# A change to a kernel

A Trainium2 kernel in raw Bass. Each change is traced through the code before it is run; then its result is given, and at the end why.

## The inputs

From the reference program:

~~~python
kernel_name = 'mk_audio_tower_d1_tok_audfeat512_r4_8d91f5'
~~~

The reference program's inputs, by name, type and shape:

~~~text
x: float32 [64, 196, 96]
L0_tok_kv_w: float32 [1152, 96]
L0_tok_kv_g: float32 [1152]
L0_tok_kv_b: float32 [1152]
L0_tok_kv_m: float32 [1152]
L0_tok_kv_v: float32 [1152]
L0_tok_q_w: float32 [384, 96]
L0_tok_q_g: float32 [384]
L0_tok_q_b: float32 [384]
L0_tok_q_m: float32 [384]
L0_tok_q_v: float32 [384]
L0_tok_proj_w: float32 [128, 768]
L0_tok_proj_g: float32 [128]
L0_tok_proj_b: float32 [128]
L0_tok_proj_m: float32 [128]
L0_tok_proj_v: float32 [128]
L0_tok_attention_biases: float32 [12, 196]
L0_tok_bias_idxs: int32 [49, 196]
L0_attn_W_Q: float32 [128, 128]
L0_attn_W_K: float32 [128, 128]
L0_attn_W_V: float32 [128, 128]
L0_attn_W_G: float32 [128, 128]
L0_attn_W_O: float32 [128, 128]
L0_attn_gn_weight: float32 [128]
L0_attn_gn_bias: float32 [128]
L0_ffn_gate_w: float32 [128, 16]
L0_ffn_w1: float32 [16, 128, 512]
L0_ffn_b1: float32 [16, 512]
L0_ffn_w2: float32 [16, 512, 128]
L0_ffn_b2: float32 [16, 128]
L0_ffn_sw1: float32 [128, 512]
L0_ffn_sb1: float32 [512]
L0_ffn_sw2: float32 [512, 128]
L0_ffn_sb2: float32 [128]
~~~

## The kernel

This version passes the check below. Parts that the changes do not touch are left out, as marked.

~~~python
import math
from contextlib import ExitStack
import numpy as np
import concourse.bass as bass
from concourse import mybir
F32 = mybir.dt.float32
BF16 = mybir.dt.bfloat16
I32 = mybir.dt.int32
ALU = mybir.AluOpType
ACT = mybir.ActivationFunctionType
AX = mybir.AxisListType
ds = bass.ds
B, RES, STRIDE = 64, 14, 2
N = RES * RES
NQ = (RES // STRIDE) ** 2
C = 96
CA = C + 1
H, KD, VD = 12, 32, 64
DH = H * VD
NOFF = N
HALF = N // 2
ROWS = H * NQ
CH = 5
CR = -(-ROWS // CH)
D = 128
T2 = 2 * NQ
NP = B // 2
T = B * NQ
EPS = 1e-5
RH, RD = 8, 16
TG = 4
NG = NP // TG
GT = TG * T2
E = 16
HID = 512
HC = HID // 128
CAP = T // E
TH = CAP // 2
EC = 8
ROW = D + E
SA, SB_ = -(-CAP // 16), 16
SLOTS = SA * SB_
RING = 4
EG = 8
def chunk_rows(c):
    return min(CR, ROWS - c * CR)
def build(nc, d, out):
    with ExitStack() as ctx:
        tok_scope = ExitStack()
        scope = [ctx]
        def sb(name, shape, dt=F32):
            return scope[0].enter_context(nc.sbuf_tensor(name, shape, dt))
        def sem(name):
            return ctx.enter_context(nc.semaphore(name))
        bank = [ctx.enter_context(nc.psum_tensor(f"bank{k}", [128, 512], F32)) for k in range(8)]
        s_bank, t_bank, m_bank = bank[0:3], bank[3:5], bank[5:8]
        prob_rows = nc.dram_tensor("prob_rows", [T, ROW], F32).ap()
        list_d = nc.dram_tensor("list_scratch", [E, SLOTS], F32).ap()
        bias_d = nc.dram_tensor("bias_scratch", [3, H, NQ * N], F32).ap()
        ident = sb("ident", [128, 128])
# ... lines 61 to 69 left out
        before = sb("before", [128, 128])
# ... lines 71 to 88 left out
        v_aug = sb("v_aug", [CA, H, VD + 1])
# ... lines 90 to 98 left out
        x_n = [sb(f"x_n{p}", [HALF, 4, CA]) for p in range(2)]
# ... lines 100 to 102 left out
        p_t = sb("p_t", [HALF, 2, ROWS])
        px_t = sb("px_t", [CA, H, T2])
# ... lines 105 to 107 left out
        o_a = sb("o_a", [T2, DH])
# ... lines 109 to 208 left out
        t_ready, pt_copied = sem("t_ready"), sem("pt_copied")
        px_ready, px_copied = sem("px_ready"), sem("px_copied")
        o_ready, o_read, o_rec_done = sem("o_ready"), sem("o_read"), sem("o_rec_done")
        u_ready, a_ready = sem("u_ready"), sem("a_ready")
        at_ready, at_copied = sem("at_ready"), sem("at_copied")
        h_ready, h_copied = sem("h_ready"), sem("h_copied")
        dve_waited, pool_waited = sem("dve_waited"), sem("pool_waited")
        idx_flat = d["idx"].rearrange("q k -> (q k)")
        W7 = 7 * N
        def row_of_h(g):
            return h_all[:, g, :]
        with nc.Block() as block:
            @block.sync
            def _(sp):
# ... lines 223 to 231 left out
                sp.dma_start(par_v[:], d["par_v"].partition_broadcast(128)).then_inc(wts_in, 16)
                sp.dma_start(ident[:], d["ident"]).then_inc(wts_in, 16)
                def load_x(i, p):
                    sp.dma_start(x_t[p][0:C, :], d["x_t"][:, ds(i * 2 * N, 2 * N)]).then_inc(x_in[p], 16)
                    sp.dma_start(x_n[p][:, :, 0:C],
                                 d["x"][ds(i * 2, 2)].rearrange("b (s p) c -> p (b s) c", s=2)).then_inc(x_in[p], 16)
                load_x(0, 0)
# ... lines 239 to 255 left out
                             (before, "before"), (iota_slot, "iota_slot"), (tok_col, "tok_col"), (tile_num, "tile_num"), (diag, "diag")):
# ... lines 257 to 259 left out
                with sp.Fori(1, NP // 2) as j:
                    for p in range(2):
                        sp.wait_ge(o_ready, 2 * (2 * j + p) - 2)
                        load_x(2 * j + p, p)
                sp.wait_ge(h_copied, NP)
# ... lines 265 to 267 left out
                def load_expert(e, p):
                    sp.dma_start(w1[p][:], d["w1"][ds(e, 1)].rearrange("e d h -> (e d) h")).then_inc(ew_in[p], 16)
                    sp.dma_start(w2[p][:], d["w2"][ds(e, 1)].rearrange("e k c n -> (e k) c n")).then_inc(ew_in[p], 16)
                    sp.dma_start(b1[p][:], d["b1"][ds(e, 1)].rearrange("e k c -> (e k) c")).then_inc(ew_in[p], 16)
                    sp.dma_start(b2[p][:], d["b2"][ds(e, 1)].rearrange("e n -> (e n)").partition_broadcast(TH)).then_inc(ew_in[p], 16)
# ... lines 273 to 289 left out
            def _(pool):
                for p in range(2):
                    if p:
                        pool.wait_ge(ones_set, 2 * p)
                    nc.gpsimd.memset(x_t[p][C:CA, :], 1.0).then_inc(ones_set, 1)
                    pool.wait_ge(ones_set, 2 * p + 1)
                    nc.gpsimd.memset(x_n[p][:, :, C:CA], 1.0).then_inc(ones_set, 1)
                pool.wait_ge(h_copied, NP)
                pool.wait_ge(wts2_in, WTS2)
                def decay_b(g, u, first=False):
                    k = TG * g + u
                    pool.wait_ge(sb_copied, k + 1)
                    if not (first and u < 2):
                        pool.wait_ge(pv_ready, k - 1)
                    nc.gpsimd.tensor_tensor(sc[u % 2][:, RH // 2:RH, :], sc_tmp[:], decay[:, RH // 2:RH, :], ALU.mult).then_inc(sb_done, 1)
                def squares(g):
                    pool.wait_ge(c_ready, g + 1)
                    nc.gpsimd.tensor_tensor(ret_sq[:], ret_c[:], ret_c[:], ALU.mult).then_inc(sq_ready, 1)
                def gate_input(g):
                    pool.wait_ge(gn_ready, g + 1)
                    nc.gpsimd.tensor_tensor(ret_n[:], ret_n[:], gn_w[:].unsqueeze(1).to_broadcast([T2, TG, D]), ALU.mult).then_inc(pool_step, 1)
                    pool.wait_ge(pool_step, 2 * g + 1)
                    nc.gpsimd.tensor_tensor(ret_n[:], ret_n[:], gn_b[:].unsqueeze(1).to_broadcast([T2, TG, D]), ALU.add).then_inc(pool_step, 1)
                    pool.wait_ge(pool_step, 2 * g + 2)
                    zg = gate_all[:, ds(TG * g, TG), :]
                    nc.gpsimd.tensor_tensor(zg, ret_n[:], zg, ALU.add).then_inc(z_done, 1)
# ... lines 316 to 330 left out
                def gather(e, p):
                    nc.gpsimd.tensor_copy(idx2[p][:, 0:1], idx_all[:, ds(e, 1)])
                    nc.gpsimd.tensor_copy(idx2[p][:, 1:2], idx_all[:, ds(e + E, 1)]).then_inc(idx_copied, 1)
                    pool.wait_ge(idx_copied, e + 1)
                    pool.sem_inc(pool_waited, 1)
                    for s in range(2):
                        nc.gpsimd.indirect_dma_start(out=tok[p][s][:], out_offset=None, in_=prob_rows,
                                                     in_offset=bass.IndirectOffsetOnAxis(ap=idx2[p][:, s:s + 1], axis=0)).then_inc(tok_in[p], 16)
# ... lines 339 to 344 left out
                def before_scattered(e):
                    if not (isinstance(e, int) and e == 0):
                        pool.wait_ge(scattered, 32 * e)
                def scatter(e, p):
                    pool.wait_ge(y_done, 2 * e + 2)
                    pool.sem_inc(pool_waited, 1)
                    for s in range(2):
                        nc.gpsimd.indirect_dma_start(out=out, out_offset=bass.IndirectOffsetOnAxis(ap=idx2[p][:, s:s + 1], axis=0),
                                                     in_=y[p][s][:], in_offset=None, compute_op=ALU.add).then_inc(scattered, 16)
                def step_expert(e, p):
                    before_scattered(e)
                    gather(e + RING - 1, (p - 1) % RING)
                    scatter(e, p)
# ... lines 358 to 360 left out
                    for p in range(RING):
                        step_expert(RING * j + p, p)
                step_expert(E - RING, 0)
                for p in range(1, RING):
                    before_scattered(E - RING + p)
                    scatter(E - RING + p, p)
            @block.scalar
            def _(act):
                for k in range(7):
                    if k >= 2:
                        act.wait_ge(bias_stored[k % 2], 48 * (k // 2))
                    for n in range(4):
                        act.wait_ge(bias_mm, 4 * k + n + 1)
                        last = nc.scalar.mul(bias_out[:, k % 2, n * 343:(n + 1) * 343], s_bank[n % 2][0:96, 0:343], -1.0)
                        last.then_inc(bank_read, 1)
                    act.wait_ge(bank_read, 4 * (k + 1))
                    act.sem_inc(bias_copied, 1)
                    if k == 1:
                        act.wait_ge(set_dve, 2)
                        nc.scalar.activation(s_qk[:, 0, :], s_qk[:, 0, :], ACT.Sqrt).then_inc(set_act, 1)
                        nc.scalar.activation(s_v[:, 0, :], s_v[:, 0, :], ACT.Sqrt).then_inc(set_act, 1)
                def exps(k, kp):
                    for c in range(CH):
                        m = chunk_rows(c)
                        act.wait_ge(ttr_done, CH * k + c + 1)
                        nc.scalar.activation(probs[0:m, kp, c, :], probs[0:m, kp, c, :], ACT.Exp,
                                             bias=neg_max[0:m, kp, c:c + 1], scale=-1.0).then_inc(exp_done, 1)
                def copy_px(k, b, f0):
                    for a in range(2):
                        act.wait_ge(px_ready, 2 * k + a + 1)
                        nc.scalar.copy(px_t[:, a * 6:(a + 1) * 6, b * NQ:(b + 1) * NQ],
                                       m_bank[(f0 + a) % 3][0:CA, 0:6 * NQ].rearrange("p (h q) -> p h q", h=6)).then_inc(px_copied, 1)
                def copy_at(i):
                    for a in range(2):
                        act.wait_ge(at_ready, 2 * i + a + 1)
                        nc.scalar.copy(a_t[:, 3 * a:3 * a + 3, :],
                                       m_bank[1 + a][:, 0:3 * T2].rearrange("p (c t) -> p c t", c=3)).then_inc(at_copied, 1)
                def relu(i):
                    act.wait_ge(o_read, 2 * i + 2)
                    nc.scalar.activation(o_u[:], o_sb[:], ACT.Relu, bias=three[:, 0:1]).then_inc(u_ready, 1)
                def body(i, first=False, last=False):
                    exps(2 * i + 1, 1)
                    if not first:
                        relu(i - 1)
                    copy_px(2 * i, 0, 0)
                    if not last:
                        exps(2 * i + 2, 0)
                    copy_px(2 * i + 1, 1, 2)
                    if not first:
                        copy_at(i - 1)
                exps(0, 0)
                body(0, first=True)
                with act.Fori(1, NP - 1) as i:
                    body(i)
                body(NP - 1, last=True)
                relu(NP - 1)
                copy_at(NP - 1)
                act.wait_ge(h_copied, NP)
                def root_ln(n):
                    act.wait_ge(var_ready, n + 1)
                    nc.scalar.activation(rstd[:], rstd[:], ACT.Sqrt).then_inc(std_ready, 1)
                def scores_b(g, u, first=False):
                    k = TG * g + u
                    act.wait_ge(sb_ready, k + 1)
                    if not (first and u < 1):
                        act.wait_ge(sb_done, k)
                    nc.scalar.copy(sc_tmp[:], bank[6][0:T2, 0:GT].rearrange("p (h t) -> p h t", h=TG)).then_inc(sb_copied, 1)
                def copy_lt(g):
                    act.wait_ge(lt_ready, g + 1)
                    nc.scalar.copy(ln_t[:], bank[0][:, 0:GT]).then_inc(lt_copied, 1)
                def copy_k(g):
                    act.wait_ge(k_ready, g + 1)
                    nc.scalar.copy(k_t[:], bank[2][:, 0:GT]).then_inc(k_copied, 1)
                def copy_vg(g):
                    for a in range(2):
                        act.wait_ge(vg_ready, 2 * g + a + 1)
                        vg = bank[3 + a][0:T2, :].rearrange("p (u v) -> p u v", u=2)
                        nc.scalar.copy(v_sb[:, 2 * a:2 * a + 2, :], vg[:, :, 0:D])
                        nc.scalar.copy(gate_all[:, ds(TG * g + 2 * a, 2), :], vg[:, :, D:2 * D]).then_inc(vg_copied, 1)
                def copy_ret(g, first=False):
                    act.wait_ge(pv_ready, TG * g + TG)
                    if not first:
                        act.wait_ge(c_ready, g)
                    nc.scalar.copy(ret[:], bank[7][0:T2, :].rearrange("p (h r) -> p h r", r=RD)).then_inc(ret_copied, 1)
                def root_gn(g):
                    act.wait_ge(gvar_ready, g + 1)
                    nc.scalar.activation(gstd[:], gstd[:], ACT.Sqrt).then_inc(gstd_ready, 1)
# ... lines 448 to 471 left out
                def silu(g, p):
                    act.wait_ge(z_done, g + 1)
                    nc.scalar.activation(z[p][:], gate_all[:, ds(TG * g, TG), :], ACT.Silu).then_inc(zs_ready, 1)
                def copy_zt(g, p, first=False):
                    act.wait_ge(zt_ready, g + 1)
                    if not first:
                        act.wait_ge(wo_ready, g - 1)
                    nc.scalar.copy(z_t[p][:], bank[0][:, 0:GT]).then_inc(zt_copied, 1)
# ... lines 480 to 492 left out
                def copy_hnt(g, p, first=False):
                    act.wait_ge(hnt_ready, g + 1)
                    if not first:
                        act.wait_ge(lg_ready, g - 1)
                    nc.scalar.copy(hn_g[p][:], bank[2 * p][:, 0:GT]).then_inc(hng_copied, 1)
                    nc.scalar.copy(hn_t[:, ds(GT * g, GT)], bank[2 * p][:, 0:GT]).then_inc(hnt_copied, 1)
                def take_logits(g, p):
                    act.wait_ge(lg_ready, g + 1)
                    nc.scalar.copy(logit[:, ds(TG * g, TG), :], bank[1 + 2 * p][0:T2, 0:TG * E].rearrange("p (u e) -> p u e", u=TG)).then_inc(lg_done, 1)
# ... lines 502 to 511 left out
                def gelu_shared(g, p, first=False):
                    for c in range(HC):
                        act.wait_ge(sh_ready, HC * g + c + 1)
                        if c == 0 and not first:
                            act.wait_ge(shy_ready, g - 1)
                        nc.scalar.activation(hid[p][:, c, :], bank[c][:, 0:GT], ACT.Gelu_apprx_tanh, bias=sb1[:, c:c + 1]).then_inc(sh_gelu, 1)
# ... lines 518 to 522 left out
                def copy_tt(e, p):
                    act.wait_ge(tt_ready, e + 1)
                    nc.scalar.copy(tok_t[p][:], bank[0][:, 0:CAP]).then_inc(tt_copied, 1)
                def gelu_expert(e, p):
                    for c in range(HC):
                        act.wait_ge(eh_ready, 2 * e + c // 2 + 1)
                        nc.scalar.activation(ehid[p % 2][:, c, :], bank[1 + c // 2][:, (c % 2) * CAP:(c % 2 + 1) * CAP], ACT.Gelu_apprx_tanh,
                                             bias=b1[p][:, c:c + 1]).then_inc(eh_gelu, 1)
# ... lines 531 to 540 left out
            def _(dve):
                done = [0]
                def setup(ins):
                    done[0] += 1
                    ins.then_inc(set_dve, 1)
                    return done[0]
                def hot(k):
                    dve.wait_ge(idx_in[k % 2], 16 * (k // 2 + 1))
                    if k >= 2:
                        dve.wait_ge(bias_mm, 4 * (k - 1))
                    nc.vector.tensor_scalar(onehot[k % 2][:, 0, :], idx_f[:, k % 2, :], iota_off[:, 0:1], None, ALU.is_equal)
                    nc.vector.tensor_scalar(onehot[k % 2][:, 1, :], idx_f[:, k % 2, :], iota_off[:, 1:2], None, ALU.is_equal).then_inc(hot_made, 1)
# ... lines 553 to 581 left out
                hot(5)
                setup(nc.vector.tensor_tensor(v_aug[0:C, :, 0:VD], v_w[:].rearrange("c (h e) -> c h e", h=H),
                                              s_v[0:C, 0, 0:DH].rearrange("c (h e) -> c h e", h=H), ALU.mult))
                setup(nc.vector.tensor_copy(v_aug[C:CA, :, 0:VD], s_v[C:CA, 1, 0:DH].rearrange("c (h e) -> c h e", h=H)))
                setup(nc.vector.memset(v_aug[0:C, :, VD:VD + 1], 0.0))
                setup(nc.vector.memset(v_aug[C:CA, :, VD:VD + 1], 1.0))
                setup(nc.vector.tensor_tensor(proj[:], proj[:], s_v[:, 0, DH:DH + D].unsqueeze(1).to_broadcast([128, DH // 128, D]), ALU.mult))
                dve.wait_ge(set_dve, done[0])
# ... lines 590 to 593 left out
                for n in range(3):
                    dve.wait_ge(mat_ready, n + 1)
                    nc.vector.tensor_copy(qk_mat[:, 4 * n:4 * n + 4, :], m_bank[n][0:CA, 0:4 * CA].rearrange("p (h c) -> p h c", h=4)).then_inc(mat_copied, 1)
                def add_bias(k, kp, first=False, chunks=range(CH)):
                    if not first and 0 in chunks:
                        dve.wait_ge(t_ready, 3 * k - 3)
                    for c in chunks:
# ... lines 601 to 609 left out
                def copy_pt(k, kk, t):
                    if True:
                        w = chunk_cols(t)
                        dve.wait_ge(t_ready, 3 * k + t + 1)
                        nc.vector.tensor_copy(p_t[:, :, 2 * CR * t:2 * CR * t + w],
                                              t_bank[(3 * kk + t) % 2][0:HALF, 0:4 * CR].rearrange("p (s r) -> p s r", s=2)[:, :, 0:w]).then_inc(pt_copied, 1)
                def copy_g(i, g):
                    if True:
                        dve.wait_ge(g_ready, 3 * i + g + 1)
                        nc.vector.tensor_copy(g_t[:, :, 4 * g * NQ:4 * (g + 1) * NQ].rearrange("p b (h q) -> p h b q", h=4),
                                              m_bank[g][0:CA, 0:4 * T2].rearrange("p (h b q) -> p h b q", h=4, b=2)).then_inc(g_copied, 1)
                def take_o(i, first=False):
                    for a in range(2):
                        o = m_bank[a][0:T2, 0:6 * (VD + 1)].rearrange("p (h e) -> p h e", h=6)
                        dve.wait_ge(o_ready, 2 * i + a + 1)
                        nc.vector.reciprocal(o_rec[:, a, :], o[:, :, VD]).then_inc(o_rec_done, 1)
                        dve.wait_ge(o_rec_done, 2 * i + a + 1)
                        if a == 0 and not first:
                            dve.wait_ge(a_ready, i)
                        nc.vector.tensor_tensor(o_sb[:, a * 6 * VD:(a + 1) * 6 * VD].rearrange("p (h e) -> p h e", h=6),
                                                o[:, :, 0:VD], o_rec[:, a, :].unsqueeze(2).to_broadcast([T2, 6, VD]), ALU.mult).then_inc(o_read, 1)
                def take_h(i):
                    dve.wait_ge(h_ready, i + 1)
                    nc.vector.tensor_tensor(row_of_h(i), m_bank[2][0:T2, 0:D], s_v[0:T2, 1, DH:DH + D], ALU.add).then_inc(h_copied, 1)
                def hard_swish(i, first=False):
                    dve.wait_ge(u_ready, i + 1)
                    if not first:
                        dve.wait_ge(at_ready, 2 * i)
                    nc.vector.scalar_tensor_tensor(out=o_a[:], in0=o_u[:], scalar=6.0, in1=o_sb[:], op0=ALU.min, op1=ALU.mult).then_inc(a_ready, 1)
                def body(i, first=False, second=False, last=False):
                    add_bias(2 * i + 1, 1, first=first)
                    copy_pt(2 * i, 0, 0)
                    copy_pt(2 * i, 0, 1)
                    if not last:
                        copy_g(i + 1, 0)
                    copy_pt(2 * i, 0, 2)
                    if not last:
                        copy_g(i + 1, 1)
                        copy_g(i + 1, 2)
                    for t in range(2):
                        copy_pt(2 * i + 1, 1, t)
                    if not last:
                        add_bias(2 * i + 2, 0, chunks=range(0, 2))
                    copy_pt(2 * i + 1, 1, 2)
                    if not last:
                        add_bias(2 * i + 2, 0, chunks=range(2, CH))
                    if not first:
                        hard_swish(i - 1, first=second)
                    take_o(i, first=first)
                    if not first:
                        take_h(i - 1)
# ... lines 661 to 679 left out
                def moments(g):
                    for u in range(TG):
                        nc.vector.bn_stats(stats[:, u, :], h_all[:, ds(TG * g + u, 1), :].rearrange("p a c -> p (a c)")).then_inc(ln_step, 1)
                    dve.wait_ge(ln_step, LN1 * g + TG)
                    dve.sem_inc(dve_waited, 1)
                    for u in range(TG):
                        nc.vector.bn_aggr(mean_var[:, u, :], stats[:, u, :]).then_inc(ln_step, 1)
                    dve.wait_ge(ln_step, LN1 * g + 2 * TG)
                    nc.vector.tensor_scalar_add(rstd[:], mean_var[:, :, 1], EPS).then_inc(var_ready, 1)
                def normalise(g, first=False):
                    dve.wait_ge(std_ready, g + 1)
                    nc.vector.reciprocal(rstd[:], rstd[:]).then_inc(ln_step, 1)
                    dve.wait_ge(ln_step, LN1 * g + LN1)
                    if not first:
                        dve.wait_ge(lt_ready, g)
                    for u in range(TG):
                        ins = nc.vector.tensor_scalar(ln[:, u, :], h_all[:, ds(TG * g + u, 1), :].rearrange("p a c -> p (a c)"),
                                                      mean_var[:, u, 0:1], rstd[:, u:u + 1], ALU.subtract, ALU.mult)
                    ins.then_inc(ln_ready, 1)
                def group_norm_a(g):
                    dve.wait_ge(ret_copied, g + 1)
                    nc.vector.tensor_reduce(gmean[:], ret[:], AX.X, ALU.add).then_inc(gn_step, 1)
                    dve.wait_ge(gn_step, GN1 * g + 1)
                    nc.vector.tensor_scalar(gmean[:], gmean[:], 1.0 / RD, None, ALU.mult).then_inc(gn_step, 1)
                    dve.wait_ge(gn_step, GN1 * g + 2)
                    nc.vector.tensor_tensor(ret_c[:], ret[:], gmean[:].unsqueeze(2).to_broadcast([T2, TG * RH, RD]), ALU.subtract).then_inc(c_ready, 1)
                def group_norm_b(g):
                    dve.wait_ge(sq_ready, g + 1)
                    nc.vector.tensor_reduce(gstd[:], ret_sq[:], AX.X, ALU.add).then_inc(gn_step, 1)
                    dve.wait_ge(gn_step, GN1 * g + 3)
                    nc.vector.tensor_scalar(gstd[:], gstd[:], 1.0 / RD, EPS, ALU.mult, ALU.add).then_inc(gvar_ready, 1)
                def group_norm_c(g, first=False):
                    dve.wait_ge(gstd_ready, g + 1)
                    nc.vector.reciprocal(gstd[:], gstd[:]).then_inc(gn_step, 1)
                    dve.wait_ge(gn_step, GN1 * g + 4)
                    if not first:
                        dve.wait_ge(z_done, g)
                    nc.vector.tensor_tensor(ret_n[:].rearrange("p u (h r) -> p (u h) r", h=RH), ret_c[:],
                                            gstd[:].unsqueeze(2).to_broadcast([T2, TG * RH, RD]), ALU.mult).then_inc(gn_ready, 1)
                def spread_q(g, u, first=False):
                    k = TG * g + u
                    if u == 0:
                        dve.wait_ge(q_ready, g + 1)
                    if not (first and u < 2):
                        dve.wait_ge(sb_ready, k - 1)
                    nc.vector.tensor_tensor(q_heads[u % 2][:], bank[1][:, u * T2:(u + 1) * T2].unsqueeze(1).to_broadcast([D, RH, T2]),
                                            head_mask[:].unsqueeze(2).to_broadcast([D, RH, T2]), ALU.mult).then_inc(qm_made, 1)
                def decay_a(g, u, first=False):
                    k = TG * g + u
                    dve.wait_ge(sa_ready, k + 1)
                    if not (first and u < 2):
                        dve.wait_ge(pv_ready, k - 1)
                    nc.vector.tensor_tensor(sc[u % 2][:, 0:RH // 2, :], bank[5][0:T2, 0:GT].rearrange("p (h t) -> p h t", h=TG),
                                            decay[:, 0:RH // 2, :], ALU.mult).then_inc(sa_done, 1)
# ... lines 734 to 764 left out
                STAT = 2 * TG
                def residual(g, p):
                    dve.wait_ge(wo_ready, g + 1)
                    hg = h_all[:, ds(TG * g, TG), :]
                    nc.vector.tensor_tensor(hg, bank[1 + 2 * p][0:T2, :].rearrange("p (u c) -> p u c", u=TG), hg, ALU.add).then_inc(h2_done, 1)
                def moments2(g):
                    dve.wait_ge(h2_done, g + 1)
                    dve.sem_inc(dve_waited, 1)
                    for u in range(TG):
                        nc.vector.bn_stats(stats2[:, u, :], h_all[:, ds(TG * g + u, 1), :].rearrange("p a c -> p (a c)")).then_inc(stat_step, 1)
                    dve.wait_ge(stat_step, STAT * g + TG)
                    dve.sem_inc(dve_waited, 1)
                    for u in range(TG):
                        nc.vector.bn_aggr(mean_var2[:, u, :], stats2[:, u, :]).then_inc(stat_step, 1)
                    dve.wait_ge(stat_step, STAT * g + 2 * TG)
                    nc.vector.tensor_copy(mean_all[:, ds(TG * g, TG)], mean_var2[:, :, 0])
                    nc.vector.tensor_scalar_add(rstd_all[:, ds(TG * g, TG)], mean_var2[:, :, 1], EPS).then_inc(stats_done, 1)
# ... lines 782 to 794 left out
                def second_norm(g, p, first=False):
                    if not first:
                        dve.wait_ge(rows_copied, g - 1)
                        dve.wait_ge(hnt_ready, g - 1)
                    for u in range(TG):
                        ins = nc.vector.tensor_scalar(hn[p][:, u, :], h_all[:, ds(TG * g + u, 1), :].rearrange("p a c -> p (a c)"),
                                                      mean_all[:, ds(TG * g + u, 1)], rstd_all[:, ds(TG * g + u, 1)], ALU.subtract, ALU.mult)
                    ins.then_inc(hn_ready, 1)
# ... lines 803 to 809 left out
                def then(ins):
                    m[0] += 1
                    ins.then_inc(step, 1)
                    dve.wait_ge(step, m[0])
# ... lines 814 to 830 left out
                SEARCH = 5
                def search(q, base):
                    nc.vector.tensor_tensor(cand[:], thr[:], bit[:], ALU.bitwise_or).then_inc(step, 1)
                    dve.wait_ge(step, base + 1)
                    nc.vector.tensor_scalar(above[:], xp[:], cand[:].bitcast(F32), None, ALU.is_ge, ALU.add, accum_out=cnt[:]).then_inc(cnt_ready, 1)
                    dve.wait_ge(tot_ready, q + 1)
                    nc.vector.tensor_scalar(mask[:], bank[6][:, 0:1], CAP - 0.5, -1.0, ALU.is_ge, ALU.mult).then_inc(step, 1)
                    dve.wait_ge(step, base + 2)
                    nc.vector.tensor_tensor(cand[:], mask[:], bit[:], ALU.bitwise_and).then_inc(step, 1)
                    nc.vector.tensor_scalar(bit[:], bit[:], 1, None, ALU.logical_shift_right).then_inc(step, 1)
                    dve.wait_ge(step, base + 4)
                    nc.vector.tensor_tensor(thr[:], thr[:], cand[:], ALU.bitwise_or).then_inc(step, 1)
                    dve.wait_ge(step, base + 5)
                def shared(g, p, base, first=False):
                    for q in range(4):
                        search(4 * g + q, base + SEARCH * q)
                    dve.wait_ge(shy_ready, g + 1)
                    if not first:
                        dve.wait_ge(out_sent[p], 16 * ((g - p) // 2) if isinstance(g, int) else 8 * (g - p))
                    nc.vector.tensor_tensor(out_g[p][:], bank[5 + 2 * p][0:T2, :].rearrange("p (u c) -> p u c", u=TG),
                                            h_all[:, ds(TG * g, TG), :], ALU.add).then_inc(shy_taken, 1)
# ... lines 852 to 896 left out
                def take_y(e, p, first=False):
                    dve.wait_ge(ey_ready, e + 1)
                    dve.wait_ge(ew_in[p], 64 * (e // RING + 1) if isinstance(e, int) else 16 * (e - p) + 64)
                    if not first:
                        dve.wait_ge(scattered, 32 * (e - RING + 1))
                    for s in range(2):
                        nc.vector.tensor_tensor(y[p][s][:], bank[3][0:TH, s * D:(s + 1) * D], b2[p][:], ALU.add).then_inc(ey_taken, 1)
                    for s in range(2):
                        dve.wait_ge(ey_taken, 2 * e + s + 1)
                        nc.vector.tensor_scalar(y[p][s][:], y[p][s][:], tok[p][s][:, ds(D + e, 1)], None, ALU.mult).then_inc(y_done, 1)
# ... lines 907 to 912 left out
            def _(pe):
# ... lines 914 to 924 left out
                for h in range(H):
                    ins = nc.tensor.matmul(m_bank[h // 4][0:CA, (h % 4) * CA:(h % 4 + 1) * CA], q_aug[:, h, :], k_aug[:, h, :], start=True, stop=True)
                    if h % 4 == 3:
                        ins.then_inc(mat_ready, 1)
                def g_product(i, g, p, first=False):
                    if g == 0:
                        pe.wait_ge(x_in[p], 32 * (i // 2 + 1) if isinstance(i, int) else 16 * (i - p) + 32)
                    if first:
                        pe.wait_ge(mat_copied, 3)
                    elif isinstance(i, int) and i == 1:
                        pe.wait_ge(g_copied, g + 1)
                    elif g < 2:
                        pe.wait_ge(o_read, 2 * i - 3 + g)
                    elif not (isinstance(i, int) and i == 2):
                        pe.wait_ge(h_copied, i - 2)
                    xs = x_t[p][:, :].rearrange("c (b y x) -> c b y x", b=2, y=RES)[:, :, ::STRIDE, ::STRIDE]
                    for h in range(4):
                        ins = nc.tensor.matmul(m_bank[g][0:CA, h * T2:(h + 1) * T2].rearrange("c (b y x) -> c b y x", b=2, y=7),
                                               qk_mat[:, 4 * g + h, :], xs, start=True, stop=True)
                    ins.then_inc(g_ready, 1)
                def s_product(k, b, p, first=False, chunks=range(CH)):
                    for c in chunks:
                        m = chunk_rows(c)
                        if c % 2 == 0 and not first:
                            pe.wait_ge(ttr_done, CH * (k - 1) + min(c + 2, CH))
                        ins = nc.tensor.matmul(s_bank[c // 2][0:m, (c % 2) * N:(c % 2 + 1) * N], g_t[:, b, c * CR:c * CR + m],
                                               x_t[p][:, b * N:(b + 1) * N], start=True, stop=True)
                        if c % 2 == 1 or c == CH - 1:
                            ins.then_inc(s_ready, 1)
                def turn_probs(k, kp, f0, first=False, groups=range(3)):
                    for t in groups:
                        pe.wait_ge(exp_done, CH * k + min(2 * t + 2, CH))
                        if not (first and t < 2):
                            pe.wait_ge(pt_copied, 3 * k + t - 1)
                        for c in range(2 * t, min(2 * t + 2, CH)):
                            m = chunk_rows(c)
                            for s in range(2):
                                o = s * 2 * CR + (c - 2 * t) * CR
                                ins = nc.tensor.transpose(t_bank[(f0 + t) % 2][0:HALF, o:o + m], probs[0:m, kp, c, s * HALF:(s + 1) * HALF], ident[0:m, 0:m])
                        ins.then_inc(t_ready, 1)
                def px_product(k, b, p, f0, waits):
                    for a in range(2):
                        pe.wait_ge(pt_copied, 3 * k + 2 + a)
                        waits(a)
                        for s in range(2):
                            ins = nc.tensor.matmul(m_bank[(f0 + a) % 3][0:CA, 0:6 * NQ], x_n[p][:, 2 * b + s, :], p_t[:, s, a * 6 * NQ:(a + 1) * 6 * NQ],
                                                   start=(s == 0), stop=(s == 1))
                        ins.then_inc(px_ready, 1)
                def turn_a(i):
                    for a in range(2):
                        if a == 0:
                            pe.wait_ge(a_ready, i + 1)
                        for c in range(3):
                            ins = nc.tensor.transpose(m_bank[1 + a][:, c * T2:(c + 1) * T2], o_a[:, (3 * a + c) * 128:(3 * a + c + 1) * 128], ident[0:T2, 0:T2])
                        ins.then_inc(at_ready, 1)
                def project(i):
                    pe.wait_ge(at_copied, 2 * i + 2)
                    for c in range(DH // 128):
                        ins = nc.tensor.matmul(m_bank[2][0:T2, 0:D], a_t[:, c, :], proj[:, c, :], start=(c == 0), stop=(c == DH // 128 - 1))
                    ins.then_inc(h_ready, 1)
                def o_product(i, first):
                    for a in range(2):
                        pe.wait_ge(px_copied, 4 * i + 4)
                        if a == 1 and not first:
                            pe.wait_ge(at_copied, 2 * i - 1)
                        for h in range(6):
                            ins = nc.tensor.matmul(m_bank[a][0:T2, h * (VD + 1):(h + 1) * (VD + 1)], px_t[:, 6 * a + h, :], v_aug[:, 6 * a + h, :],
                                                   start=True, stop=True)
                        ins.then_inc(o_ready, 1)
                def body(i, p, first=False, last=False):
                    s_product(2 * i + 1, 1, p)
                    turn_probs(2 * i, 0, 0, first=first, groups=range(0, 2))
                    if not last:
                        g_product(i + 1, 0, 1 - p)
                    turn_probs(2 * i, 0, 0, groups=range(2, 3))
                    if not last:
                        g_product(i + 1, 1, 1 - p)
                        g_product(i + 1, 2, 1 - p)
                    def before_px0(a):
                        if not last:
                            pe.wait_ge(g_copied, 3 * (i + 1) + 1 + a)
                        else:
                            pe.wait_ge(o_read, 2 * i - 1 + a)
                    px_product(2 * i, 0, p, 0, before_px0)
                    turn_probs(2 * i + 1, 1, 3, groups=range(0, 2))
                    if not last:
                        pe.wait_ge(g_copied, 3 * (i + 1) + 3)
                        s_product(2 * i + 2, 0, 1 - p, chunks=range(0, 2))
                    turn_probs(2 * i + 1, 1, 3, groups=range(2, 3))
                    if not last:
                        s_product(2 * i + 2, 0, 1 - p, chunks=range(2, CH))
                    def before_px1(a):
                        if a == 1:
                            pe.wait_ge(px_copied, 4 * i + 1)
                        elif last:
                            pe.wait_ge(h_copied, i - 1)
                    px_product(2 * i + 1, 1, p, 2, before_px1)
                    if not first:
                        pe.wait_ge(px_copied, 4 * i + 3)
                        turn_a(i - 1)
                    o_product(i, first)
                    if not first:
                        project(i - 1)
                pe.wait_ge(ones_set, 4)
                for g in range(3):
                    g_product(0, g, 0, first=True)
                pe.wait_ge(g_copied, 3)
                pe.wait_ge(bank_read, 28)
                s_product(0, 0, 0, first=True)
                body(0, 0, first=True)
                body(1, 1)
                with pe.Fori(1, NP // 2 - 1) as j:
                    body(2 * j, 0)
                    body(2 * j + 1, 1)
                body(NP - 2, 0)
                body(NP - 1, 1, last=True)
                pe.wait_ge(o_read, 2 * NP)
                pe.wait_ge(h_copied, NP - 1)
                turn_a(NP - 1)
                project(NP - 1)
                pe.wait_ge(wts2_in, WTS2)
                pe.wait_ge(h_copied, NP)
                def turn_ln(g):
                    pe.wait_ge(ln_ready, g + 1)
                    for u in range(TG):
                        ins = nc.tensor.transpose(bank[0][:, u * T2:(u + 1) * T2], ln[:, u, :], ident[0:T2, 0:T2])
                    ins.then_inc(lt_ready, 1)
                def queries_keys(g, first=False):
                    pe.wait_ge(lt_copied, g + 1)
                    if not first:
                        pe.wait_ge(qm_made, TG * g)
                    nc.tensor.matmul(bank[1][:, 0:GT], w_q[:], ln_t[:], start=True, stop=True).then_inc(q_ready, 1)
                    nc.tensor.matmul(bank[2][:, 0:GT], w_k[:], ln_t[:], start=True, stop=True).then_inc(k_ready, 1)
                def values_gate(g):
                    for a in range(2):
                        for u in range(2):
                            ins = nc.tensor.matmul(bank[3 + a][0:T2, u * 2 * D:(u + 1) * 2 * D], ln_t[:, (2 * a + u) * T2:(2 * a + u + 1) * T2], w_vg[:],
                                                   start=True, stop=True)
                        ins.then_inc(vg_ready, 1)
                def scores(g, u, first=False):
                    k = TG * g + u
                    if u == 0:
                        pe.wait_ge(k_copied, g + 1)
                    pe.wait_ge(qm_made, k + 1)
                    for a, (taken, ready) in enumerate(((sa_done, sa_ready), (sb_copied, sb_ready))):
                        if not (first and u == 0):
                            pe.wait_ge(taken, k)
                        nc.tensor.matmul(bank[5 + a][0:T2, 0:GT], k_t[:, u * T2:(u + 1) * T2], q_heads[u % 2][:, 4 * a:4 * a + 4, :],
                                         start=True, stop=True).then_inc(ready, 1)
                def values(g, u, first=False):
                    k = TG * g + u
                    pe.wait_ge(sa_done, k + 1)
                    pe.wait_ge(sb_done, k + 1)
                    if u == 0:
                        pe.wait_ge(vg_copied, 2 * g + 2)
                        if not first:
                            pe.wait_ge(ret_copied, g)
                    for h in range(RH):
                        ins = nc.tensor.matmul(bank[7][0:T2, u * D + h * RD:u * D + (h + 1) * RD], sc[u % 2][:, h, :],
                                               v_sb[:, u, h * RD:(h + 1) * RD], start=True, stop=True)
                    ins.then_inc(pv_ready, 1)
# ... lines 1086 to 1106 left out
                def turn_z(g, p, first=False):
                    pe.wait_ge(zs_ready, g + 1)
                    if not first:
                        pe.wait_ge(zt_copied, g)
                    for u in range(TG):
                        ins = nc.tensor.transpose(bank[0][:, u * T2:(u + 1) * T2], z[p][:, u, :], ident[0:T2, 0:T2])
                    ins.then_inc(zt_ready, 1)
                def out_projection(g, p, first=False):
                    pe.wait_ge(zt_copied, g + 1)
                    if not first:
                        pe.wait_ge(h2_done, g - 1)
                    for u in range(TG):
                        ins = nc.tensor.matmul(bank[1 + 2 * p][0:T2, u * D:(u + 1) * D], z_t[p][:, u * T2:(u + 1) * T2], w_o[:], start=True, stop=True)
                    ins.then_inc(wo_ready, 1)
# ... lines 1121 to 1132 left out
                def turn_hn(g, p, first=False):
                    pe.wait_ge(hn_ready, g + 1)
                    if not first:
                        pe.wait_ge(hnt_copied, g - 1)
                    for u in range(TG):
                        ins = nc.tensor.transpose(bank[2 * p][:, u * T2:(u + 1) * T2], hn[p][:, u, :], ident[0:T2, 0:T2])
                    ins.then_inc(hnt_ready, 1)
                def gate(g, p, first=False):
                    pe.wait_ge(hng_copied, g + 1)
                    if first:
                        pe.wait_ge(h2_done, NG)
                    else:
                        pe.wait_ge(lg_done, g - 1)
                    for u in range(TG):
                        ins = nc.tensor.matmul(bank[1 + 2 * p][0:T2, u * E:(u + 1) * E], hn_g[p][:, u * T2:(u + 1) * T2], gate_w[:], start=True, stop=True)
                    ins.then_inc(lg_ready, 1)
# ... lines 1149 to 1161 left out
                for j in range(TG):
                    ins = nc.tensor.transpose(bank[4][:, j * T2:(j + 1) * T2],
                                              prob_j[:, j, :], ident[0:T2, 0:T2])
                ins.then_inc(xp_ready, 1)
                def shared(g, p, first=False):
                    def total(q):
                        pe.wait_ge(cnt_ready, 4 * g + q + 1)
                        nc.tensor.matmul(bank[6][:, 0:1], same_expert[:], cnt[:], start=True, stop=True).then_inc(tot_ready, 1)
# ... lines 1170 to 1198 left out
                for j in range(TG):
                    ins = nc.tensor.transpose(bank[4][0:T2, j * 128:(j + 1) * 128], scan_e[:, j * T2:(j + 1) * T2], ident[:])
                ins.then_inc(slot_taken, 1)
                pe.wait_ge(hot_ready, TG)
                pe.wait_ge(shy_taken, NG)
                for g in range(2):
                    for k, hot in enumerate((hot_ap, hot_at)):
                        for j in range(TG):
                            for c in range(EC):
                                ins = nc.tensor.matmul(bank[5][0:EG * SA, (2 * g + k) * 128:(2 * g + k + 1) * 128],
                                                       hot[:, j, c, g * EG:(g + 1) * EG, :].rearrange("p e a -> p (e a)"),
                                                       hot_b[:, j, c, g * EG:(g + 1) * EG, :].rearrange("p e b -> p (e b)"),
                                                       start=(j == 0 and c == 0), stop=(j == TG - 1 and c == EC - 1))
                ins.then_inc(list_ready, 1)
                pe.wait_ge(list_in, 32)
                nc.tensor.transpose(bank[6][0:TH, 0:2 * E], list_r[:], ident[0:2 * E, 0:2 * E]).then_inc(lr_ready, 1)
                def turn_tok(e, p):
                    pe.wait_ge(tok_in[p], 32 * (e // RING + 1) if isinstance(e, int) else (32 // RING) * (e - p) + 32)
                    for s in range(2):
                        ins = nc.tensor.transpose(bank[0][:, s * TH:(s + 1) * TH], tok[p][s][:, 0:D], ident[0:TH, 0:TH])
                    ins.then_inc(tt_ready, 1)
                def hidden(e, p, first=False):
                    pe.wait_ge(ew_in[p], 64 * (e // RING + 1) if isinstance(e, int) else 16 * (e - p) + 64)
                    pe.wait_ge(tt_copied, e + 1)
                    for c in range(HC):
                        if not first and c % 2 == 0:
                            pe.wait_ge(eh_gelu, HC * (e - 1) + c + 2)
                        ins = nc.tensor.matmul(bank[1 + c // 2][:, (c % 2) * CAP:(c % 2 + 1) * CAP], w1[p][:, c * 128:(c + 1) * 128], tok_t[p % 2][:],
                                               start=True, stop=True)
                        if c % 2:
                            ins.then_inc(eh_ready, 1)
                def output(e, p, first=False):
                    pe.wait_ge(eh_gelu, HC * e + HC)
                    if not first:
                        pe.wait_ge(ey_taken, 2 * e)
                    for s in range(2):
                        for c in range(HC):
                            ins = nc.tensor.matmul(bank[3][0:TH, s * D:(s + 1) * D], ehid[p % 2][:, c, s * TH:(s + 1) * TH], w2[p][:, c, :],
                                                   start=(c == 0), stop=(c == HC - 1))
                    ins.then_inc(ey_ready, 1)
# ... lines 1239 to 1257 left out
SETUP_STEPS = 22
def chunk_cols(t):
    return sum(chunk_rows(c) for c in range(2 * t, min(2 * t + 2, CH)))
def constants():
    f = np.float32
    t = np.arange(T2)
    diff = (t[None, :] - t[:, None]).astype(f)
    causal = (diff >= 0) & (t[None, :] // NQ == t[:, None] // NQ)
    gammas = 1.0 - np.exp2(-5.0 - np.arange(RH, dtype=f))
    decay = np.where(causal[:, None], np.exp(diff[:, None] * np.log(gammas)[None, :, None]), 0.0) / np.sqrt(f(RD))
    r = np.arange(128)
    same = r[:, None] // EC == r[None, :] // EC
    return {
# ... lines 1271 to 1274 left out
        "iota_slot": np.tile(np.arange(SB_, dtype=f), (T2, 1)),
        "tok_col": np.arange(T2, dtype=f)[:, None],
        "tile_num": np.tile((TG * np.arange(EC)[None, :] + np.arange(TG)[:, None]).astype(f)[None], (T2, 1, 1)),
        "diag": np.repeat((np.arange(EG * SA)[:, None] // SA == np.arange(EG)[None, :]).astype(f)[:, :, None], SB_, 2),
    }
def kernel(**inputs):
# ... lines 1281 to 1283 left out
    a = {k: np.asarray(v) for k, v in inputs.items()}
    kv = a["L0_tok_kv_w"].reshape(H, KD + VD, C)
    def per_head(name, lo, hi):
        return a["L0_tok_kv_" + name].reshape(H, KD + VD)[:, lo:hi]
    arrays = {
        "x": a["x"],
# ... lines 1290 to 1292 left out
        "iota_off": np.arange(NOFF, dtype=np.float32).reshape(2, HALF).T,
        "ident": np.eye(128, dtype=np.float32),
        "q_w": a["L0_tok_q_w"].reshape(H, KD, C).transpose(1, 0, 2),
        "k_w": kv[:, :KD].transpose(1, 0, 2),
# ... lines 1297 to 1307 left out
        "par_qk": np.stack([np.concatenate([a["L0_tok_q_" + n].reshape(H, KD).T, per_head(n, 0, KD).T], 1) for n in "gbmv"], 1),
        "par_v": np.stack([np.concatenate([per_head(n, KD, KD + VD).reshape(-1), a["L0_tok_proj_" + n]]) for n in "gbmv"]),
    }
    nc = _bacc.Bacc("TRN2", target_bir_lowering=False, num_devices=1)
    feed, d = {}, {}
    for name, v in arrays.items():
        v = np.ascontiguousarray(v)
        feed[f"in_{name}_dram"] = v
        d[name] = nc.dram_tensor(f"in_{name}_dram", v.shape, _mybir.dt.from_np(v.dtype), kind="ExternalInput").ap()
    out = nc.dram_tensor("out_dram", (T, D), F32, kind="ExternalOutput").ap()
# ... lines 1318 to 1321 left out
~~~

## The check

Each version is built for the chip and then run in the instruction-level simulator with its race detector on. The run must end, and the outputs must be finite and agree with the reference within bounds. A version can fail by a data race, a semaphore race, a deadlock, NaN or inf, wrong values, a read of memory that it has not written, or a refusal by the build. The simulator fills memory that was never written with NaN and refuses most reads of bytes that still belong to an earlier tile.

## Change 1, to the kernel above

~~~diff
--- before.py
+++ after.py
@@ -385,11 +385,11 @@
                         act.wait_ge(ttr_done, CH * k + c + 1)
                         nc.scalar.activation(probs[0:m, kp, c, :], probs[0:m, kp, c, :], ACT.Exp,
                                              bias=neg_max[0:m, kp, c:c + 1], scale=-1.0).then_inc(exp_done, 1)
-                def copy_px(k, b, f0):
+                def copy_px(k, b, banks):
                     for a in range(2):
                         act.wait_ge(px_ready, 2 * k + a + 1)
                         nc.scalar.copy(px_t[:, a * 6:(a + 1) * 6, b * NQ:(b + 1) * NQ],
-                                       m_bank[(f0 + a) % 3][0:CA, 0:6 * NQ].rearrange("p (h q) -> p h q", h=6)).then_inc(px_copied, 1)
+                                       m_bank[banks[a]][0:CA, 0:6 * NQ].rearrange("p (h q) -> p h q", h=6)).then_inc(px_copied, 1)
                 def copy_at(i):
                     for a in range(2):
                         act.wait_ge(at_ready, 2 * i + a + 1)
@@ -402,10 +402,10 @@
                     exps(2 * i + 1, 1)
                     if not first:
                         relu(i - 1)
-                    copy_px(2 * i, 0, 0)
+                    copy_px(2 * i, 0, (0, 1))
                     if not last:
                         exps(2 * i + 2, 0)
-                    copy_px(2 * i + 1, 1, 2)
+                    copy_px(2 * i + 1, 1, (0, 2))
                     if not first:
                         copy_at(i - 1)
                 exps(0, 0)
@@ -962,35 +962,33 @@
                                 o = s * 2 * CR + (c - 2 * t) * CR
                                 ins = nc.tensor.transpose(t_bank[(f0 + t) % 2][0:HALF, o:o + m], probs[0:m, kp, c, s * HALF:(s + 1) * HALF], ident[0:m, 0:m])
                         ins.then_inc(t_ready, 1)
-                def px_product(k, b, p, f0, waits):
+                def px_product(k, b, p, banks, waits):
                     for a in range(2):
                         pe.wait_ge(pt_copied, 3 * k + 2 + a)
                         waits(a)
                         for s in range(2):
-                            ins = nc.tensor.matmul(m_bank[(f0 + a) % 3][0:CA, 0:6 * NQ], x_n[p][:, 2 * b + s, :], p_t[:, s, a * 6 * NQ:(a + 1) * 6 * NQ],
+                            ins = nc.tensor.matmul(m_bank[banks[a]][0:CA, 0:6 * NQ], x_n[p][:, 2 * b + s, :], p_t[:, s, a * 6 * NQ:(a + 1) * 6 * NQ],
                                                    start=(s == 0), stop=(s == 1))
                         ins.then_inc(px_ready, 1)
-                def turn_a(i):
-                    for a in range(2):
-                        if a == 0:
-                            pe.wait_ge(a_ready, i + 1)
-                        for c in range(3):
-                            ins = nc.tensor.transpose(m_bank[1 + a][:, c * T2:(c + 1) * T2], o_a[:, (3 * a + c) * 128:(3 * a + c + 1) * 128], ident[0:T2, 0:T2])
-                        ins.then_inc(at_ready, 1)
+                def turn_a(i, a):
+                    if a == 0:
+                        pe.wait_ge(a_ready, i + 1)
+                    for c in range(3):
+                        ins = nc.tensor.transpose(m_bank[1 + a][:, c * T2:(c + 1) * T2], o_a[:, (3 * a + c) * 128:(3 * a + c + 1) * 128], ident[0:T2, 0:T2])
+                    ins.then_inc(at_ready, 1)
                 def project(i):
                     pe.wait_ge(at_copied, 2 * i + 2)
                     for c in range(DH // 128):
                         ins = nc.tensor.matmul(m_bank[2][0:T2, 0:D], a_t[:, c, :], proj[:, c, :], start=(c == 0), stop=(c == DH // 128 - 1))
                     ins.then_inc(h_ready, 1)
-                def o_product(i, first):
-                    for a in range(2):
-                        pe.wait_ge(px_copied, 4 * i + 4)
-                        if a == 1 and not first:
-                            pe.wait_ge(at_copied, 2 * i - 1)
-                        for h in range(6):
-                            ins = nc.tensor.matmul(m_bank[a][0:T2, h * (VD + 1):(h + 1) * (VD + 1)], px_t[:, 6 * a + h, :], v_aug[:, 6 * a + h, :],
-                                                   start=True, stop=True)
-                        ins.then_inc(o_ready, 1)
+                def o_product(i, a, first):
+                    pe.wait_ge(px_copied, 4 * i + 3 + a)
+                    if a == 1 and not first:
+                        pe.wait_ge(at_copied, 2 * i - 1)
+                    for h in range(6):
+                        ins = nc.tensor.matmul(m_bank[a][0:T2, h * (VD + 1):(h + 1) * (VD + 1)], px_t[:, 6 * a + h, :], v_aug[:, 6 * a + h, :],
+                                               start=True, stop=True)
+                    ins.then_inc(o_ready, 1)
                 def body(i, p, first=False, last=False):
                     s_product(2 * i + 1, 1, p)
                     turn_probs(2 * i, 0, 0, first=first, groups=range(0, 2))
@@ -1005,7 +1003,7 @@
                             pe.wait_ge(g_copied, 3 * (i + 1) + 1 + a)
                         else:
                             pe.wait_ge(o_read, 2 * i - 1 + a)
-                    px_product(2 * i, 0, p, 0, before_px0)
+                    px_product(2 * i, 0, p, (0, 1), before_px0)
                     turn_probs(2 * i + 1, 1, 3, groups=range(0, 2))
                     if not last:
                         pe.wait_ge(g_copied, 3 * (i + 1) + 3)
@@ -1014,15 +1012,19 @@
                     if not last:
                         s_product(2 * i + 2, 0, 1 - p, chunks=range(2, CH))
                     def before_px1(a):
-                        if a == 1:
+                        if a == 0:
                             pe.wait_ge(px_copied, 4 * i + 1)
                         elif last:
                             pe.wait_ge(h_copied, i - 1)
-                    px_product(2 * i + 1, 1, p, 2, before_px1)
-                    if not first:
-                        pe.wait_ge(px_copied, 4 * i + 3)
-                        turn_a(i - 1)
-                    o_product(i, first)
+                    px_product(2 * i + 1, 1, p, (0, 2), before_px1)
+                    if not first:
+                        pe.wait_ge(px_copied, 4 * i + 2)
+                        turn_a(i - 1, 0)
+                    o_product(i, 0, first)
+                    if not first:
+                        pe.wait_ge(px_copied, 4 * i + 4)
+                        turn_a(i - 1, 1)
+                    o_product(i, 1, first)
                     if not first:
                         project(i - 1)
                 pe.wait_ge(ones_set, 4)
@@ -1040,7 +1042,8 @@
                 body(NP - 1, 1, last=True)
                 pe.wait_ge(o_read, 2 * NP)
                 pe.wait_ge(h_copied, NP - 1)
-                turn_a(NP - 1)
+                for a in range(2):
+                    turn_a(NP - 1, a)
                 project(NP - 1)
                 pe.wait_ge(wts2_in, WTS2)
                 pe.wait_ge(h_copied, NP)
~~~

### Trace

1. The hunks, in order.
- ACT `copy_px(k, b, banks)`: the bank operand becomes `m_bank[banks[a]]`; semaphores stay `px_ready` and `px_copied`.
- ACT `body`: even image keeps (0, 1); odd image goes from banks (2, 0) to (0, 2).
- PE `px_product`: same bank parameter.
- PE `turn_a(i, a)`: one half per call, banks 1 + a, `a_ready`, `at_ready`.
- PE `o_product(i, a, first)`: one half per call, banks 0 and 1; its `px_copied` wait goes from 4i+4 to 4i+3+a.
- PE `body`: `before_px1` swaps its two conditions; the tail becomes turn_a 0, o 0, turn_a 1, o 1, project, with waits 4i+2 and 4i+4.
- After the loop: `turn_a` is called for both halves.

2. Do producer and reader name the same bank? For k = 2i, PE writes banks 0, 1 and ACT reads 0, 1. For k = 2i+1, PE has `(0, 2)` and ACT has `(0, 2)`. Each reader waits `px_ready >= 2k+a+1`. For i = 1, k = 3, the counts are 7 for bank 0 and 8 for bank 2, matching increments 7 and 8. Names and counts agree.

3. Can px(2i+1, a=0) overwrite bank 0 too early? Its last tenant is px(2i, a=0), read by ACT copy number 4i+1. `before_px1(0)` waits `px_copied, 4*i+1`. At i = 0 that is 1; at i = 15, 61; at i = NP-1 = 31, 125. The copy is complete, since the increment is on the copy itself. Closed.

4. Can px(2i+1, a=1) overwrite bank 2 too early? When not last, g_product(i+1, 2) used bank 2, and `pe.wait_ge(g_copied, 3*(i+1)+3)` comes before this product. At i = 0 that is 6, the third copy of g set 1.

 For the last body, i = 31, no g product exists. The previous tenant is project(29), issued in body 30. take_h(29) raises `h_copied` to 30, and `elif last: pe.wait_ge(h_copied, i - 1)` waits for 30. The condition moved with the bank. Closed.

5. Who now guards bank 1 for turn_a(i-1, 0)? Its last tenant is px(2i, a=1), copy number 4i+2. The odd image no longer uses bank 1, nor did it before. `pe.wait_ge(px_copied, 4*i+2)` covers it: 6 at i = 1, 62 at i = 15, 126 at i = 31. The source `o_a` is covered by `a_ready >= i`, from hard_swish(i-1). Closed.

6. o_product(i, 0) writes bank 0 after only 4i+3. Bank 0's tenant is px(2i+1, a=0), exactly copy 4i+3. Under the old bank choice that bank would have needed 4i+4, so this point rests on the changed mapping.

 The operand `px_t[:, 6*a+h, :]` for a = 0 needs rows 0 to 5 over both images. Copy 4i+1 fills columns 0:49, and 4i+3 fills 49:98. At i = 0 the wait is 3, after copies 1, 2 and 3. ACT may still be writing rows 6 to 11 with copy 4, which are different bytes, while reading bank 2, a different bank. Closed.

7. turn_a(i-1, 1) writes bank 2 after `px_copied >= 4i+4`, the copy of px(2i+1, a=1) out of bank 2. The older h result in bank 2 was taken earlier: g_product(i+1, 2) waits `h_copied >= i-1` once i+1 > 2, and step 4 has the last body. For i = 1 there is no earlier h. Closed.

8. o_product(i, 1) writes bank 1, last written by turn_a(i-1, 0). ACT's copy_at(i-1), a = 0, is increment 2i-1 of `at_copied`, and that is the wait. Its rows 6 to 11 of `px_t` are complete at `4*i+3+1`. For i = 0 there is no turn_a, and px_copied 4 also covers px(0, a=1) in bank 1. Then `project` waits `at_copied >= 2i`, so both banks of a_t are copied before bank 2 is reused. Closed.

9. Are banks safe into the next body? g_product(i+2, 0) runs in body i+1 and waits o_read 2(i+2)-3 = 2i+1; group 1 waits 2i+2. Group 2 waits h_copied i, the take_h(i-1) issued in body i.

 Early exception: g_product(2, 2) in body 1 has no h wait. Its bank 2 was last used by px(1, a=1), and body 0's o_product(0, 1) already waited px_copied 4. g_product(1, g) in body 0 waits `g_copied >= g+1`. In the last body, px(62) waits o_read 61 and 62, taking both halves of o from body 30. Closed.

10. Does anything lose WAR protection from the split? copy_px(2i+2) overwrites `px_t` only after px_ready 4i+5, signalled by a PE matmul after both o products; the Trainium skill's tensor engine page says matmuls start and complete in program order. copy_at(i-1) overwrites a_t after an at_ready that follows project(i-2) on PE.

 hard_swish(i) overwrites o_a after at_ready 2i, thus after both halves of turn_a(i-1). SP's load_x(i) waits o_ready 2i-2, the second o product of body i-2, which follows all its px products. `p_t` is still rewritten only after transposes that PE issues behind the earlier px product. Closed.

11. Can the new interleaving deadlock? Take i = 1. PE passes px(2) on g copies, and ACT copies 5 and 6 while PE goes on. Beside their `pt_copied` waits, px(3, 0) waits only for 5 and px(3, 1) needs no new wait. ACT finishes exps(4), whose scores PE issued earlier, then copies 7 and 8.

 DVE reaches hard_swish(0) after add_bias(4); it needs u_ready 1, which ACT gave before copy_px(2). Thus a_ready 1 arrives, and turn_a(0, 0) gives at_ready 1. ACT's copy_at half 0 follows copy 8 and gives at_copied 1. o(1, 0) and turn_a(0, 1) need neither DVE's take_o nor at_copied. Then o(1, 1) runs on at_copied 1, and project on at_copied 2, whose at_ready 2 was already issued.

 take_o(1) waits o_ready 3 then 4, both coming without o_read 3. take_h(0) follows. There is no cycle; symbolic i keeps the same order.

12. Concurrent engines on a bank: DVE may read bank 0 (o half 0) while PE writes bank 2 and ACT reads bank 1 or 2. Bank 2 is not written while ACT reads copy 4i+4, because turn_a half 1 waits for it. Bank 1 under copy_at half 0 is protected by at_copied 2i-1. No pair shares a bank unordered.

13. Epilogue: o_read 64 frees banks 0 and 1; h_copied 31 = take_h(30) frees bank 2. Then turn_a(31, 0) waits a_ready 32, turn_a(31, 1) follows, and project waits at_copied 64. ACT's final `copy_at(NP - 1)` matches at_ready 63, 64. The totals of every semaphore are unchanged. Shapes and start flags are unchanged too; px groups still use start at s = 0 and stop at s = 1. add_bias is partly left out, but it touches s_bank and probs, whose waits on PE are not altered.

14. Weighing: no fault was found. The riskiest new access is o_product(i, 0) writing bank 0 and reading half of `px_t` at 4i+3. It is closed by `pe.wait_ge(px_copied, 4 * i + 3 + a)` together with the `(0, 2)` mapping on both engines. The forecast is that the version passes.

Verdict before the run: it passes the check (chance of passing: 95 in 100).

### Result

The version passed the check.

## Why change 1 passed

A near version failed with a data race:

~~~text
PsumBankConflict: PSUM bank conflict (core 0): Activation READ(bank5) and the earlier PE WRITE(bank5) both use PSUM bank 5, partitions 0-31, and nothing orders them: the earlier instruction is PE instruction #141 and engine Activation is only synchronized with PE instructions through #135.
Prior Instruction I-3198 :  PE Matmult out=[dt.float32@bank5_set+325:[[512, 98], [1, 65]]] in=[dt.float32@v_aug_set+325:[[780, 97], [1, 65]], dt.float32@px_t_set+490:[[1176, 97], [1, 98]]] start_tensor_calc=True stop_tensor_calc=True tile_size=(128, 128) tile_position=(0, 0)  update:S[o_ready]++1
[cut]
~~~

From that version to this one (the hunks that bear on the fault; 2 others are left out):

~~~diff
--- before.py
+++ after.py
@@ -386,9 +386,9 @@
                         nc.scalar.activation(probs[0:m, kp, c, :], probs[0:m, kp, c, :], ACT.Exp,
                                              bias=neg_max[0:m, kp, c:c + 1], scale=-1.0).then_inc(exp_done, 1)
-                def copy_px(k, b, f0):
+                def copy_px(k, b, banks):
                     for a in range(2):
                         act.wait_ge(px_ready, 2 * k + a + 1)
                         nc.scalar.copy(px_t[:, a * 6:(a + 1) * 6, b * NQ:(b + 1) * NQ],
-                                       m_bank[(f0 + a) % 3][0:CA, 0:6 * NQ].rearrange("p (h q) -> p h q", h=6)).then_inc(px_copied, 1)
+                                       m_bank[banks[a]][0:CA, 0:6 * NQ].rearrange("p (h q) -> p h q", h=6)).then_inc(px_copied, 1)
                 def copy_at(i):
                     for a in range(2):
@@ -403,8 +403,8 @@
                     if not first:
                         relu(i - 1)
-                    copy_px(2 * i, 0, 0)
+                    copy_px(2 * i, 0, (0, 1))
                     if not last:
                         exps(2 * i + 2, 0)
-                    copy_px(2 * i + 1, 1, 2)
+                    copy_px(2 * i + 1, 1, (0, 2))
                     if not first:
                         copy_at(i - 1)
@@ -963,19 +963,18 @@
                                 ins = nc.tensor.transpose(t_bank[(f0 + t) % 2][0:HALF, o:o + m], probs[0:m, kp, c, s * HALF:(s + 1) * HALF], ident[0:m, 0:m])
                         ins.then_inc(t_ready, 1)
-                def px_product(k, b, p, f0, waits):
+                def px_product(k, b, p, banks, waits):
                     for a in range(2):
                         pe.wait_ge(pt_copied, 3 * k + 2 + a)
                         waits(a)
                         for s in range(2):
-                            ins = nc.tensor.matmul(m_bank[(f0 + a) % 3][0:CA, 0:6 * NQ], x_n[p][:, 2 * b + s, :], p_t[:, s, a * 6 * NQ:(a + 1) * 6 * NQ],
+                            ins = nc.tensor.matmul(m_bank[banks[a]][0:CA, 0:6 * NQ], x_n[p][:, 2 * b + s, :], p_t[:, s, a * 6 * NQ:(a + 1) * 6 * NQ],
                                                    start=(s == 0), stop=(s == 1))
                         ins.then_inc(px_ready, 1)
-                def turn_a(i):
-                    for a in range(2):
-                        if a == 0:
-                            pe.wait_ge(a_ready, i + 1)
-                        for c in range(3):
-                            ins = nc.tensor.transpose(m_bank[1 + a][:, c * T2:(c + 1) * T2], o_a[:, (3 * a + c) * 128:(3 * a + c + 1) * 128], ident[0:T2, 0:T2])
-                        ins.then_inc(at_ready, 1)
+                def turn_a(i, a):
+                    if a == 0:
+                        pe.wait_ge(a_ready, i + 1)
+                    for c in range(3):
+                        ins = nc.tensor.transpose(m_bank[1 + a][:, c * T2:(c + 1) * T2], o_a[:, (3 * a + c) * 128:(3 * a + c + 1) * 128], ident[0:T2, 0:T2])
+                    ins.then_inc(at_ready, 1)
                 def project(i):
                     pe.wait_ge(at_copied, 2 * i + 2)
@@ -983,13 +982,12 @@
                         ins = nc.tensor.matmul(m_bank[2][0:T2, 0:D], a_t[:, c, :], proj[:, c, :], start=(c == 0), stop=(c == DH // 128 - 1))
                     ins.then_inc(h_ready, 1)
-                def o_product(i, first):
-                    for a in range(2):
-                        pe.wait_ge(px_copied, 4 * i + 3 + a)
-                        if a == 1 and not first:
-                            pe.wait_ge(at_copied, 2 * i - 1)
-                        for h in range(6):
-                            ins = nc.tensor.matmul(m_bank[a][0:T2, h * (VD + 1):(h + 1) * (VD + 1)], px_t[:, 6 * a + h, :], v_aug[:, 6 * a + h, :],
-                                                   start=True, stop=True)
-                        ins.then_inc(o_ready, 1)
+                def o_product(i, a, first):
+                    pe.wait_ge(px_copied, 4 * i + 3 + a)
+                    if a == 1 and not first:
+                        pe.wait_ge(at_copied, 2 * i - 1)
+                    for h in range(6):
+                        ins = nc.tensor.matmul(m_bank[a][0:T2, h * (VD + 1):(h + 1) * (VD + 1)], px_t[:, 6 * a + h, :], v_aug[:, 6 * a + h, :],
+                                               start=True, stop=True)
+                    ins.then_inc(o_ready, 1)
                 def body(i, p, first=False, last=False):
                     s_product(2 * i + 1, 1, p)
@@ -1015,13 +1013,17 @@
                         s_product(2 * i + 2, 0, 1 - p, chunks=range(2, CH))
                     def before_px1(a):
-                        if a == 1:
+                        if a == 0:
                             pe.wait_ge(px_copied, 4 * i + 1)
                         elif last:
                             pe.wait_ge(h_copied, i - 1)
-                    px_product(2 * i + 1, 1, p, 2, before_px1)
-                    if not first:
-                        pe.wait_ge(px_copied, 4 * i + 3)
-                        turn_a(i - 1)
-                    o_product(i, first)
+                    px_product(2 * i + 1, 1, p, (0, 2), before_px1)
+                    if not first:
+                        pe.wait_ge(px_copied, 4 * i + 2)
+                        turn_a(i - 1, 0)
+                    o_product(i, 0, first)
+                    if not first:
+                        pe.wait_ge(px_copied, 4 * i + 4)
+                        turn_a(i - 1, 1)
+                    o_product(i, 1, first)
                     if not first:
                         project(i - 1)
~~~

The easiest place to break is `o_product(i, 0, first)`, which writes `m_bank[0]`, that is `bank[5]`, once `pe.wait_ge(px_copied, 4 * i + 3 + a)` passes at 4i+3. This is safe only if the third copy of the body, or an earlier one, is the one that empties that bank. In this version `(0, 2)` on both engines makes copy 4i+3 read bank 0 and copy 4i+4 read bank 2. Half 0 also reads only heads 0 to 5 of `px_t`, complete at 4i+3.

The near version has the same wait with the start bank 2: `m_bank[(f0 + a) % 3]` gives banks 2 and 0. Copy 4i+4 reads bank 0 while the product that waited for 4i+3 writes it. The message fits: output offset 325 is 5 × 65, and `px_t` offset 490 is 5 × 98, so the PE write is h = 5 of half 0. Activation was synchronized through #135, six instructions before #141. That likely is body 0, where six matmuls follow the px product with no `turn_a` between. The reader is likely `copy_px(1, 1, 2)` at a = 1.

The kernel before the change kept that mapping safe with `pe.wait_ge(px_copied, 4 * i + 4)`. The deciding rule is in the message and on the PSUM page: two engines on one bank and quadrant must be ordered.

The trace in hindsight. The forecast was right. Step 6 decided it: bank 0's tenant is now copy 4i+3, and "Under the old bank choice that bank would have needed 4i+4" is exactly the near version's fault. Steps 3 to 5 and 7 to 9 close other bank reuses, step 13 those of the epilogue, and their counts recompute. Step 13 rested on left-out lines where it says of add_bias that "it touches s_bank and probs". The pass settles for the simulator the deadlock doubt of step 11 and the shared-bank doubt of step 12; a chip run is not run.

To carry over. When a wait on a shared copy counter is lowered so that a product can start earlier, check which copy empties the bank it writes and which copies fill the operand it reads, with the bank mapping of both engines written out.
